# A change to a kernel

A Trainium2 kernel in raw Bass. Each change is traced through the code before it is run; then its result is given, and at the end why.

## The inputs

From the reference program:

~~~python
kernel_name = 'mk_perceiver_d1_seqx_r2_e246e9'
~~~

The reference program's inputs, by name, type and shape:

~~~text
x: float32 [8, 64, 512]
ctx_1024: float32 [8, 1601, 512]
L0_xattn_Wq: float32 [512, 512]
L0_xattn_bq: float32 [512]
L0_xattn_Wk: float32 [512, 512]
L0_xattn_bk: float32 [512]
L0_xattn_Wv: float32 [512, 512]
L0_xattn_bv: float32 [512]
L0_xattn_Wo: float32 [512, 512]
L0_xattn_bo: float32 [512]
L0_attn_Wk: float32 [512, 64]
L0_attn_Wv: float32 [512, 64]
L0_attn_Wq: float32 [8, 512, 64]
L0_attn_Wp: float32 [512, 512]
L0_attn_bp: float32 [512]
L0_ffn_rW: float32 [512, 8]
L0_ffn_rb: float32 [8]
L0_ffn_W1: float32 [8, 512, 2048]
L0_ffn_b1: float32 [8, 2048]
L0_ffn_W2: float32 [8, 2048, 512]
L0_ffn_b2: float32 [8, 512]
L0_ffn_sW1: float32 [2, 512, 2048]
L0_ffn_sb1: float32 [2, 2048]
L0_ffn_sW2: float32 [2, 2048, 512]
L0_ffn_sb2: float32 [2, 512]
~~~

## The kernel

This version passes the check below. Parts that the changes do not touch are left out, as marked.

~~~python
from contextlib import ExitStack
import concourse.bass as bass
from concourse import mybir
F32 = mybir.dt.float32
F32R = mybir.dt.float32r
BF16 = mybir.dt.bfloat16
U32 = mybir.dt.uint32
I32 = mybir.dt.int32
ALU = mybir.AluOpType
ACT = mybir.ActivationFunctionType
AX = mybir.AxisListType
P = 128
D = 512
NB = 8
NQ = 64
SKV = 1601
PARTS = [(0, 256), (256, 256), (512, 256), (768, 256), (1024, 256), (1280, 321)]
NPT = len(PARTS)
WID = 322
EPS = 1e-5
XSCALE = float(32) ** -0.5
ASCALE = float(512) ** -0.5
NE = 8
HID = 2048
NPART = NPT * NB
PER = 13
NCH = PER * NB
VR = 4
TR = 4
NR = 8
NBLK = 15
NSH = 16
NDIR = 7
NSLOT = NCH + 2 * NSH + 1
ROUTE = NCH + 15
PLACE = ROUTE + 2
STEPS = ((0, "w"), (2, "turn"), (3, "q"), (4, "kv"), (5, "sc"), (8, "pt"), (11, "pr"), (13, "t3"), (14, "g"))
LAST_TILE = (0, 1, 2, 3, 4, 5, 5, 6, 7, 8, 8, 9, 10, 11, 12)
def first(i):
    return PER * (i // NPT) + 2 * (i % NPT)
def chunks_of(i):
    return 3 if i % NPT == NPT - 1 else 2
def width(i):
    return PARTS[i % NPT][1]
def chunk(n):
    b, r = divmod(n, PER)
    q = min(r // 2, NPT - 1)
    k = r - 2 * q
    return b * NPT + q, k, min(P, PARTS[q][1] - k * P)
# ... lines 50 to 60 left out
def ending(slot, lag):
    b, r = divmod(slot - (PER - 1) - lag, PER)
    return b if r == 0 and 0 <= b < NB else None
def finished(slot):
    den, nrm = [], []
    for b in range(NB):
        lag = slot - PER * b - (PER - 1)
        last = b == NB - 1
        if lag == (2 if last else 3):
            den.append(b)
            if last:
                nrm.append((b, 0, 4))
        if lag == 4 and not last:
            nrm += [(b, 0, 2), (b, 2, 2)]
    return den, nrm
def normalised_by(b):
    return 6 * b + (3 if b == NB - 1 else 6)
def slot_of(t, d):
    if t == 3:
        return NCH + 2 + LAST_TILE[d]
    if t == 2 and d == 14:
        return NCH
    return 2 * PER * t + 2 * PER + 6 + (9 if d == 10 else d)
def tile(slot, d):
    return next((t for t in range(4) if slot_of(t, d) == slot), None)
def norm(l, t):
    return t if l == 0 else 4 + 2 * t + l - 1
def values_in(slot):
    if slot + 2 < NCH - 3:
        return slot + 2
    return slot if NCH - 3 <= slot < NCH else None
def group(slot):
    if not 0 <= slot < NCH or slot % PER % 2:
        return ()
    return (slot, slot + 1) if slot % PER < PER - 1 else (slot,)
def group_of(n):
    return group(n) or group(n - 1)
def group_before(slot):
    if slot == NCH:
        return group(NCH - 1)
    if not group(slot) or slot == 0:
        return ()
    return group(slot - 2) or group(slot - 1)
# ... lines 104 to 117 left out
def build(nc, x, ctx0, ctx1, ctx2, ctx3, ctx4, ctx5, wq, bq, wk, bk, wv, bv, wo, bo, ak, av, aq, ap_, abp, rw, rb,
# ... lines 119 to 121 left out
    with st:
        def sb(name, shape, dt=F32):
            return st.enter_context(nc.sbuf_tensor(name, shape, dt))
        bank = [st.enter_context(nc.psum_tensor(f"bank{i}", [P, 512], F32)) for i in range(2)]
        sc = st.enter_context(nc.psum_tensor("sc", [P, 4, 512], F32))
        bank += [sc[:, i, :] for i in range(4)]
        bank += [st.enter_context(nc.psum_tensor(f"bank{i}", [P, 512], F32)) for i in range(6, 8)]
# ... lines 129 to 132 left out
        xres = sb("xres", [P, 4, D])
        xn = sb("xn", [P, 4, D])
        xT = sb("xT", [P, 4, D])
        stats = sb("stats", [P, 4, 6])
        mv = sb("mv", [P, 4, 2])
        sd = sb("sd", [P, 4])
        rstd = sb("rstd", [P, 4])
        bqt = sb("bqt", [P, 4])
        bqs = sb("bqs", [P, 4])
        bkt = sb("bkt", [P, 4])
        bvt = sb("bvt", [P, 4, 64])
        bot = sb("bot", [P, D])
        bpt = sb("bpt", [P, D])
# ... lines 146 to 195 left out
        def sb1(name, shape, dt=F32):
            return part1.enter_context(nc.sbuf_tensor(name, shape, dt))
        wkh = sb1("wkh", [P, 4, D], F32R)
        wkl = sb1("wkl", [P, 4, D], F32R)
        wvh = sb1("wvh", [P, 4, D], F32R)
        wvl = sb1("wvl", [P, 4, D], F32R)
        cxh = sb1("cxh", [P, 2, 4, WID], F32R)
        cxl = sb1("cxl", [P, 2, 4, WID], F32R)
        ctxt = sb1("ctxt", [P, 4 * WID])
        kk = sb1("kk", [P, 2, 4, WID])
        va = sb1("va", [P, VR, D])
        wqt = sb1("wqt", [P, 4, D])
        wot = wqt
        qc = sb1("qc", [P, 4, D])
        qb = sb1("qb", [P, 2, 4, P])
        tt = sb1("tt", [P, TR, 1024])
        unit = sb1("unit", [P, 32])
        part1.close()
        wkt = tt[:, 0:2, :].rearrange("p a (c n) -> p (a c) n", c=2)
        wvt = qc
        dacc = xn[:, :, :].rearrange("p (a c) n -> p a (c n)", a=2)
        cU = xT[:, 0, :].rearrange("p (a g q) -> p a g q", a=2, g=4)
        rden = xT[:, 1, 0:256]
        cT = xT[:, 2, :].rearrange("p (g q) -> p g q", g=4)
        wsh1, wsl1 = sb("wsh1", [P, 2048], F32R), sb("wsl1", [P, 2048], F32R)
        early_ring = [sb(f"ring{i}", [P, 2048]) for i in range(3, 5)]
        wsh2, wsl2 = sb("wsh2", [P, 2048], F32R), sb("wsl2", [P, 2048], F32R)
        xBh = sb("xBh", [P, 4, 256], F32R)
        xBl = sb("xBl", [P, 4, 256], F32R)
        hh = sb("hh", [P, 4, D], F32R)
        hl = sb("hl", [P, 4, D], F32R)
        iota512 = sb("iota512", [P, D])
        sb("pad0", [P, 312])
        xr = sb("xr", [P, 2, D])
        GT = sb("GT", [P, 2, D], F32R)
        hr = sb("hr", [P, 2, D])
        late_ring = [sb(f"ring{i}", [P, 2048]) for i in range(5, 8)]
        sb("pad1", [P, 32])
        ring = [sb(f"ring{i}", [P, 2048]) for i in range(3)] + early_ring + late_ring
        wsh, wsl = [sb("wsh0", [P, 2048], F32R), wsh1, wsh2], [sb("wsl0", [P, 2048], F32R), wsl1, wsl2]
        xh, xl = (xAh, xBh), (xAl, xBl)
        hg = hr
        hTh = hh[:, :, :].rearrange("p a (b k) -> p (a b) k", b=4)
        hTl = hl[:, :, :].rearrange("p a (b k) -> p (a b) k", b=4)
        yh = xAh[:, 0:2, :].rearrange("p b k -> p (b k)")
# ... lines 241 to 245 left out
        xrows = nc.dram_tensor("xrows", (4 * P, D), F32, kind="Internal").ap()
        table = nc.dram_tensor("table", (NBLK * P, 3), F32, kind="Internal").ap()
        yrows = nc.dram_tensor("yrows", (2 * 4 * P + NBLK * P, D), F32, kind="Internal").ap()
        names = (
            "wk_in wk2_in wv_in wq_in wo_in aq_in ap_in x_in bk_in small_in ctx_in rows_in zero_in table_in tab_in even_in odd_in even_out odd_out yz_in y_in out_in "
            "k_pe v_pe s_pe p_pe d_pe wo_pe xt_pe q_pe xa_pe q2_pe kv_pe s2_pe pt_pe o_pe pr_pe t3_pe gate_pe pos_pe wt_pe tg_pe "
            "b2_pe hu_pe dn_pe ru_pe rd_pe sc_pe end_pe "
            "wkh_act wvh_act ch_act t_act ln_act ex_act rstd_act xt_act q_act qb_act "
            "exp_act xh_act gap_act wT_act ge_act wh_act rg_act yh_act "
            "pad_dve eps_dve iota_dve ones_dve wkl_dve wvl_dve cl_dve bqs_dve xr_dve proj_read f_dve "
            "cr_dve bn_dve xn_dve xa_dve xt_dve sm_dve nrm_dve xl_dve rt_dve hd_dve "
            "zero_dve wide_dve wl_dve xg_dve gt_dve rh_dve yl_dve add_dve last_dve sum_dve "
            "const_pool mask_pool iota_pool qz_pool unit_pool cl_pool da_pool k2_pool bp_pool wide_pool xa_pool nm_pool xl_pool"
        ).split()
        s = {n: st.enter_context(nc.semaphore(n)) for n in names}
        ring_in = [st.enter_context(nc.semaphore(f"ring{i}_in")) for i in range(NR)]
        b1_in = [st.enter_context(nc.semaphore(f"b1_{k}_in")) for k in range(NBLK)]
        pj = [bank[0], bank[1]]
        uses = projections()
# ... lines 265 to 267 left out
        def up_bank(s_):
            return bank[2 + s_ % 2] if s_ else bank[6]
        def unit_shared(s_, kind):
            return 2 * (s_ // 2) + kind
        def unit_routed(k, q, kind):
            return 32 + 8 * k + 4 * kind + q
        def unit_split(m):
            return m if m < 32 else unit_routed(*divmod(m - 32, 4), 1)
        def slot(n):
            return n % NR
        def ring_value(n):
            return 16 * (n // NR + 1)
        def key_bank(i, g):
            return pj[use["k", i, g] % 2] if i else bank[(0, 1, 4, 5)[g]]
        RT_DIFF, RT_SEL8, RT_W, RT_INT, RT_POS, RT_PAY, RT_TAB = 9, 13, 20, 36, 38, 46, 47
        def weights_of(buffer, g, h):
            c0 = 512 * (h // 2) + 128 * g + 64 * (h % 2)
            return buffer[:, c0:c0 + 64]
        def score_bank(n, hb):
            return sc[:, 2 * (n - group_of(n)[0]) + hb, :]
        def ctx_views(i):
            n, u = width(i), i % 2
            return (ctxt[:, 0:4 * n].rearrange("p (c k) -> p c k", c=4), cxh[:, u, :, 0:n], cxl[:, u, :, 0:n])
        def wait_rows(e, l, t):
            if t < 3:
                e.wait_ge(s["xa_pool"], 2 * t + l)
            else:
                e.wait_ge(s["xa_dve"], l)
        def sync(e):
            def load_ctx(i):
                n = width(i)
                e.dma_start(ctxt[:, 0:4 * n], ctxs[i % NPT][i // NPT]).then_inc(s["ctx_in"], 16)
# ... lines 300 to 311 left out
            def store_rows(t):
                wait_rows(e, 2, t)
                e.dma_start(xrows[P * t:P * t + P, :], xa[:]).then_inc(s["rows_in"], 16)
            def load_shared(n):
                e_, r = divmod(n % 16, 8)
                q, kind = divmod(r, 2)
                e.dma_start(ring[slot(n)][:], (w1, w2)[kind][8 + e_, q]).then_inc(ring_in[slot(n)], 16)
# ... lines 319 to 324 left out
            for n in range(NCH):
                for i in range(3, NPART):
                    if first(i - 2) - 2 == n:
                        e.wait_ge(s["cl_pool"], i - 1)
                        load_ctx(i)
                if n == 3:
                    e.wait_ge(s["zero_dve"], 2)
                    e.dma_start(table.rearrange("(p k) c -> p (k c)", p=P),
                                blank[:, :, :].rearrange("p k c -> p (k c)")).then_inc(s["zero_in"], 16)
                    e.wait_ge(s["k2_pool"], 1)
                    e.dma_start(yrows[0:8 * P, :].rearrange("(p a) (b c) -> p (a b) c", p=P, b=2),
                                K2[:, :, :].rearrange("p a k -> p (a k)").unsqueeze(1).to_broadcast([P, 16, 256])
                                ).then_inc(s["yz_in"], 16)
                if n == NCH - 12:
                    for m in range(3):
                        load_shared(m)
                t = tile(n, 0)
                if t is not None:
                    e.wait_ge(s["wo_pe"], t + 1)
                    e.dma_start(wqt[:], aq).then_inc(s["aq_in"], 16)
                t = tile(n, 3)
                if t is not None:
# ... lines 347 to 354 left out
            def wait_slot(n):
                m = n - NR
                if m < 32:
                    e.wait_ge(s["wl_dve"], m + 1)
                else:
                    k, r = divmod(m - 32, 8)
                    kind, q = divmod(r, 4)
                    if kind == 0:
                        e.wait_ge(s["ru_pe"], 4 * k + q + 1)
                    else:
                        e.wait_ge(s["wl_dve"], 32 + 4 * k + q + 1)
            e.wait_ge(s["v_pe"], NCH)
            for n in range(3, 5):
                load_shared(n)
            e.wait_ge(s["p_pe"], NCH)
            e.wait_ge(s["da_pool"], NCH)
            for n in range(5, 8):
                load_shared(n)
# ... lines 373 to 385 left out
            def load_block(k):
                ex = e.value_load(kint[0:1, k:k + 1], min_val=0, max_val=7)
                e.dma_start(b1r[:, k, :], b1[ex]).then_inc(b1_in[k], 16)
                for kind in (0, 1):
                    for q in range(4):
                        n = unit_routed(k, q, kind)
                        wait_slot(n)
                        e.dma_start(ring[slot(n)][:], (w1, w2)[kind][ex, q]).then_inc(ring_in[slot(n)], 16)
            def load_rest(k):
                if k < NBLK:
                    with e.If(blocks > k):
                        load_block(k)
                        load_rest(k + 1)
# ... lines 399 to 410 left out
        def pool(e):
# ... lines 412 to 426 left out
            e.affine_select(out=tri[:], in_=tri[:], compare_op=ALU.is_ge, fill=0.0, base=-1, pattern=[[1, P]],
                            channel_multiplier=-1).then_inc(s["iota_pool"], 1)
            e.wait_ge(s["iota_pool"], 2)
            e.iota(iotai[:, 0:P], pattern=[[1, P]], base=0, channel_multiplier=0).then_inc(s["iota_pool"], 1)
            e.wait_ge(s["iota_pool"], 3)
            e.iota(iotai[:, P:P + 120], pattern=[[1, 15], [0, 8]], base=0,
                   channel_multiplier=0).then_inc(s["iota_pool"], 1)
            e.wait_ge(s["iota_pool"], 4)
            e.iota(toki[:], pattern=[[P, 4]], base=0, channel_multiplier=1).then_inc(s["iota_pool"], 1)
            e.wait_ge(s["iota_pool"], 5)
            e.iota(iotai[:, 248:248 + NBLK], pattern=[[1, NBLK]], base=2 * 4 * P,
                   channel_multiplier=NBLK).then_inc(s["iota_pool"], 1)
            e.wait_ge(s["iota_pool"], 6)
            e.memset(qb[:], 0.0).then_inc(s["qz_pool"], 1)
            e.memset(unit[:], 1.0).then_inc(s["unit_pool"], 1)
            def context_lo(i):
                src, hi, lo = ctx_views(i)
                e.wait_ge(s["ch_act"], i + 1)
                e.tensor_tensor(lo, src, hi.bitcast(F32), ALU.subtract).then_inc(s["cl_pool"], 1)
            def sums(n):
                kn, w, y = chunk(n)[2], n % TR, (n // PER) % 2
                e.wait_ge(s["f_dve"], 2 * n + 2)
                if n:
                    e.wait_ge(s["da_pool"], n)
                if n % PER == 0:
                    if n >= 2 * PER:
                        e.wait_ge(s["d_pe"], n // PER - 1)
                    else:
                        e.wait_ge(s["q_pe"], 4)
                    e.tensor_copy(dacc[0:kn, y, :], tt[0:kn, w, :]).then_inc(s["da_pool"], 1)
                else:
                    e.tensor_tensor(dacc[0:kn, y, :], dacc[0:kn, y, :], tt[0:kn, w, :],
                                    ALU.add).then_inc(s["da_pool"], 1)
            def biased(t):
                wait_rows(e, 1, t)
                e.tensor_tensor(xres[:, t, :], xres[:, t, :], bpt[:], ALU.add).then_inc(s["bp_pool"], 1)
            def rows(l, t):
                e.wait_ge(s["rstd_act"], 2 * norm(l, t) + 2)
                if l == 1 and t:
                    e.wait_ge(s["rows_in"], 16 * t)
                e.tensor_scalar(xa[:], xres[:, t, :], mv[:, t, 0:1], rstd[:, t:t + 1], ALU.subtract,
                                ALU.mult).then_inc(s["xa_pool"], 1)
            def attention_scaled(t):
                e.wait_ge(s["nrm_dve"], t + 1)
                e.tensor_tensor(smv, smv, rs[:].unsqueeze(2).to_broadcast([P, 8, 64]), ALU.mult).then_inc(s["nm_pool"], 1)
            def split_lo(t):
                c = slice(P * (t % 2), P * (t % 2) + P)
                e.wait_ge(s["xh_act"], t + 1)
                e.tensor_tensor(xl[t // 2][:, :, c], xaT[:], xh[t // 2][:, :, c].bitcast(F32),
                                ALU.subtract).then_inc(s["xl_pool"], 1)
            e.memset(K2[:], 0.0).then_inc(s["k2_pool"], 1)
            context_lo(1)
            for n in range(NCH + 3):
                if 1 <= n < NCH + 1:
                    sums(n - 1)
                if tile(n, 1) is not None and tile(n, 1) < 3:
                    rows(1, tile(n, 1))
                if tile(n, 3) is not None and tile(n, 3) < 3:
                    biased(tile(n, 3))
# ... lines 486 to 488 left out
                    rows(2, tile(n, 12))
                if tile(n, 14) is not None and tile(n, 14) < 3:
                    split_lo(tile(n, 14))
                for i in range(2, NPART):
                    if first(i - 1) - 2 == n - 1:
                        context_lo(i)
            biased(3)
            e.wait_ge(s["wo_pe"], 4)
            e.iota(iotaw, pattern=[[1, D]], base=0, channel_multiplier=0).then_inc(s["wide_pool"], 1)
            e.wait_ge(s["rt_dve"], RT_PAY)
            e.wait_ge(s["zero_in"], 16)
            for n_ in range(2):
                for t in range(4):
# ... lines 502 to 515 left out
            def fetch_rest(k):
                if k < NBLK:
                    with e.If(blocks > k - 1):
                        fetch(k)
                        fetch_rest(k + 1)
            def store(k):
                e.wait_ge(s["yh_act"], k + 1)
                if k == 0:
                    e.wait_ge(s["yz_in"], 16)
                e.indirect_dma_start(yrows, bass.IndirectOffsetOnAxis(ap=tabi[:, 1, k:k + 1], axis=0), yr[:, k % 2, :],
                                     None).then_inc(s[("even_out", "odd_out")[k % 2]], 16)
# ... lines 527 to 533 left out
        def pe(e):
            def warm(n, dst):
                for _ in range(n):
                    e.matmul(dst[:, 0:P], ones[:], ones[:], start=True, stop=True, skip_group_check=True)
            def take(*what):
                u = use[what]
                if u >= 2:
                    e.wait_ge(s["proj_read"], u - 1)
                return pj[u % 2]
# ... lines 543 to 562 left out
            def keys(i, g):
                u, n = i % 2, width(i)
                n += n % 2
                dst = take("k", i, g)
                if g == 0:
                    e.wait_ge(s["ch_act"], i + 1)
                    e.wait_ge(s["cl_pool"], i)
                for c in range(4):
                    for x_, (a, b) in enumerate(three):
                        m = e.matmul(dst[:, 0:n], (wkh, wkl)[a][:, c, g * P:(g + 1) * P], (cxh, cxl)[b][:, u, c, 0:n],
                                     start=(c == 0 and x_ == 0), stop=(c == 3 and x_ == 2))
                m.then_inc(s["k_pe"], 1)
            def values(n):
                i, k, kn = chunk(n)
                u = i % 2
                dst = take("v", n)
                if n == 0:
                    e.wait_ge(s["wvl_dve"], 1)
                for c in range(4):
                    for x_, (a, b) in enumerate(three):
                        m = e.matmul(dst[0:kn, :], (cxh, cxl)[a][:, u, c, k * P:k * P + kn], (wvh, wvl)[b][:, c, :],
                                     start=(c == 0 and x_ == 0), stop=(c == 3 and x_ == 2))
                m.then_inc(s["v_pe"], 1)
            def scores(n):
                i, k, kn = chunk(n)
                u, b = i % 2, i // NPT
                if n % PER == 0:
                    e.wait_ge(s["qb_act"], 4 * b + 4)
                if n >= 2:
                    e.wait_ge(s["f_dve"], 2 * group_of(n)[0])
                else:
                    e.wait_ge(s["q_act"], 4)
                for g in range(4):
                    if k == 0:
                        e.wait_ge(s["proj_read"], use["k", i, g] + 1)
                    for j in range(2):
                        r = slice(64 * j, 64 * j + 64)
                        m = e.matmul(score_bank(n, j)[0:kn, P * g:P * g + P], kk[r, u, g, k * P:k * P + kn],
                                     qb[r, b % 2, g, :], start=True, stop=True)
                m.then_inc(s["s_pe"], 1)
            def weighted(n):
                kn, b = chunk(n)[2], n // PER
                head, tail = n % PER == 0, n % PER == PER - 1
                e.wait_ge(s["proj_read"], use["v", n] + 1)
                e.wait_ge(s["f_dve"], 2 * n + 2)
                if head and b >= 2:
                    e.wait_ge(s["cr_dve"], normalised_by(b - 2))
                for g in range(4):
                    for h in range(4):
                        m = e.matmul(pob[b % 2][32 * h:32 * h + 32, 64 * g:64 * g + 64],
                                     va[0:kn, n % VR, P * g + 32 * h:P * g + 32 * h + 32],
                                     weights_of(tt[0:kn, n % TR, :], g, h), start=(head and g == 0),
                                     stop=(tail and g == 3), skip_group_check=True)
                m.then_inc(s["p_pe"], 1)
# ... lines 617 to 635 left out
            def turn(t, dst):
                e.wait_ge(s["xn_dve"], t + 1)
                for c in range(4):
                    m = e.transpose(dst[:, c * P:(c + 1) * P], xn[:, t, c * P:(c + 1) * P], ident[:])
                m.then_inc(s["xt_pe"], 1)
            def gate(t):
                dst = take("g", t)
                e.wait_ge(s["proj_read"], use["t3", t] + 1)
                for c in range(4):
                    m = e.matmul(dst[:, 0:8], xaT[:, c, :], rwt[:, c, :], start=(c == 0), stop=(c == 3))
                m.then_inc(s["gate_pe"], 1)
            def turn_third(t):
                dst = take("t3", t)
                wait_rows(e, 2, t)
                for c in range(4):
                    m = e.transpose(dst[:, c * P:(c + 1) * P], xa[:, c * P:(c + 1) * P], ident[:])
                m.then_inc(s["t3_pe"], 1)
            def turn_rows(t):
                dst = take("turn", t)
                wait_rows(e, 1, t)
                for c in range(4):
                    m = e.transpose(dst[:, c * P:(c + 1) * P], xa[:, c * P:(c + 1) * P], ident[:])
                m.then_inc(s["xa_pe"], 1)
# ... lines 659 to 702 left out
            def self_output(t):
                dst = take("pr", t)
                e.wait_ge(s["proj_read"], use["o", t, 1] + 1)
                e.wait_ge(s["ap_in"], 16 * (t + 1))
                for hp in range(4):
                    m = e.matmul(dst[:], oT[:, P * hp:P * hp + P], wqt[:, hp, :], start=(hp == 0), stop=(hp == 3))
                m.then_inc(s["pr_pe"], 1)
# ... lines 710 to 777 left out
            def turn_weights():
                e.wait_ge(s["rt_dve"], RT_W)
                for t in range(4):
                    m = e.matmul(bank[1][32 * t:32 * t + 32, 0:P], wts[:, t, :], ident[:], start=True, stop=True)
                m.then_inc(s["wt_pe"], 1)
            def output_biases():
                e.wait_ge(s["wT_act"], 1)
                for t in range(4):
                    r = slice(32 * t, 32 * t + 10)
                    m = e.matmul(bank[4 + t][:], wT[r, :], b2t[r, :], start=False, stop=True, skip_group_check=True)
                m.then_inc(s["b2_pe"], 1)
# ... lines 789 to 848 left out
            def scattered(signal):
                for t in range(4):
                    for x_, y_ in enumerate((yh, yl)):
                        m = e.matmul(bank[4 + t][:], GT[:, 0, P * t:P * t + P], y_, start=False, stop=True,
                                     skip_group_check=True)
                    if signal == "end_pe" or t == 3:
                        m.then_inc(s[signal], 1)
# ... lines 856 to 892 left out
            def rest(k):
                if k < NBLK:
                    with e.If(blocks > k):
                        routed(k)
                        rest(k + 1)
# ... lines 898 to 902 left out
        def act(e):
            def context_hi(i):
                src, hi, lo = ctx_views(i)
                e.wait_ge(s["ctx_in"], 16 * (i + 1))
                if i == 0:
                    e.wait_ge(s["pad_dve"], 4)
                if i >= 2:
                    e.wait_ge(s["k_pe"], 4 * (i - 2) + 4)
                    e.wait_ge(s["v_pe"], first(i - 2) + chunks_of(i - 2))
                e.copy(hi, src).then_inc(s["ch_act"], 1)
            def queries(b, h):
                r, c0 = slice(32 * h, 32 * h + 32), 64 * (h % 2)
                if b == 0 and h == 0:
                    e.wait_ge(s["q_act"], 4)
                    e.wait_ge(s["qz_pool"], 1)
                if b >= 2 and h == 0:
                    e.wait_ge(s["s_pe"], PER * (b - 1))
                e.copy(qb[r, b % 2, :, c0:c0 + 64], qc[r, :, 64 * b:64 * b + 64]).then_inc(s["qb_act"], 1)
            def root(l, t):
                e.wait_ge(s["bn_dve"], 2 * norm(l, t) + 2)
                e.activation(sd[:, t:t + 1], mv[:, t, 1:2], ACT.Ln, bias=epsb[:, 0:1]).then_inc(s["rstd_act"], 1)
                e.wait_ge(s["rstd_act"], 2 * norm(l, t) + 1)
                e.activation(rstd[:, t:t + 1], sd[:, t:t + 1], ACT.Exp, scale=-0.5).then_inc(s["rstd_act"], 1)
            def turned(t, src):
                e.wait_ge(s["xt_pe"], t + 1)
                e.copy(xT[:, :, t * P:(t + 1) * P],
                       src[:].rearrange("p (c k) -> p c k", c=4)).then_inc(s["xt_act"], 1)
            def exponentials(t, half):
                e.wait_ge(s["sm_dve"], 2 * t + 2)
                for a in range(4 * half, 4 * half + 4):
                    m = e.activation(smv[:, a, :], smv[:, a, :], ACT.Exp, bias=mx[:, a:a + 1],
                                     accum_out=rs[:, a:a + 1])
                m.then_inc(s["exp_act"], 1)
            def split_hi(t):
                e.wait_ge(s["proj_read"], use["t3", t] + 1)
                if t == 2:
                    e.wait_ge(s["v_pe"], NCH)
                e.copy(xh[t // 2][:, :, P * (t % 2):P * (t % 2) + P], xaT[:]).then_inc(s["xh_act"], 1)
            def weights_hi(m):
# ... lines 942 to 947 left out
                wait_weights(e, m)
                e.copy(wsh[m % 3][:], ring[slot(un)][:]).then_inc(s["wh_act"], 1)
            def gelu(s_):
                e.wait_ge(s["hu_pe"], s_ + 1)
                if s_ >= 2:
                    e.wait_ge(s["hd_dve"], 2 * (s_ - 2) + 2)
                for i in range(2):
                    m = e.activation(hr[:, s_ % 2, 256 * i:256 * i + 256], up_bank(s_)[:, 256 * i:256 * i + 256],
                                     ACT.Gelu, bias=b1s[:, s_ % NSH // 8, 2 * (s_ % 8) + i:2 * (s_ % 8) + i + 1])
                m.then_inc(s["ge_act"], 1)
            e.preload_act_table_set("natural_log_exp_and_others")
            e.wait_ge(s["wk_in"], 16)
            e.copy(wkh[:, 0:2, :], wkt[:, 0:2, :]).then_inc(s["wkh_act"], 1)
            context_hi(0)
            e.wait_ge(s["wk2_in"], 16)
            e.copy(wkh[:, 2:4, :], wkt[:, 2:4, :]).then_inc(s["wkh_act"], 1)
            e.wait_ge(s["eps_dve"], 1)
            for t in range(4):
                root(0, t)
            turned(0, bank[2])
            turned(2, bank[6])
            e.wait_ge(s["wv_in"], 16)
            e.copy(wvh[:], wvt[:]).then_inc(s["wvh_act"], 1)
            context_hi(1)
            e.wait_ge(s["bqs_dve"], 1)
            e.wait_ge(s["wvl_dve"], 1)
            for g in range(4):
                e.wait_ge(s["q_pe"], g + 1)
                e.activation(qc[:, g, :], bank[(6, 7, 2, 3)[g]][:], ACT.Identity, bias=bqs[:, g:g + 1],
                             scale=XSCALE).then_inc(s["q_act"], 1)
            for h in range(4):
                queries(0, h)
            for n in range(NSLOT):
                for m in group(n):
                    kn = chunk(m)[2]
                    if m >= TR:
                        e.wait_ge(s["da_pool"], m - TR + 1)
                        e.wait_ge(s["p_pe"], m - TR + 1)
                    e.wait_ge(s["s_pe"], m + 1)
                    for hb in range(2):
                        e.activation(tt[0:kn, m % TR, 512 * hb:512 * hb + 512], score_bank(m, hb)[0:kn, :], ACT.Relu,
                                     scale=-1.0).then_inc(s["t_act"], 1)
                for m in group(n):
                    w, kn = m % TR, chunk(m)[2]
                    for hb in range(2):
                        r = slice(512 * hb, 512 * hb + 512)
                        e.wait_ge(s["t_act"], 2 * m + hb + 1)
                        e.activation(tt[0:kn, w, r], tt[0:kn, w, r], ACT.Ln, bias=1.0).then_inc(s["ln_act"], 1)
                    for hb in range(2):
                        r = slice(512 * hb, 512 * hb + 512)
                        e.wait_ge(s["ln_act"], 2 * m + hb + 1)
                        e.activation(tt[0:kn, w, r], tt[0:kn, w, r], ACT.Exp, scale=-1.0).then_inc(s["ex_act"], 1)
                for i in range(2, NPART):
                    if first(i - 1) - 2 == n:
                        context_hi(i)
                b, h = divmod(n + 5, PER)
                if 0 < b < NB and h < 4:
                    queries(b, h)
                if tile(n, 0) is not None:
                    root(1, tile(n, 0))
                for half in range(2):
                    if tile(n, 5 + half) is not None and tile(n, 5 + half) < 3:
                        exponentials(tile(n, 5 + half), half)
                if tile(n, 11) is not None:
# ... lines 1012 to 1060 left out
            def rest(k):
                if k < NBLK:
                    with e.If(blocks > k):
                        routed(k)
                        rest(k + 1)
# ... lines 1066 to 1068 left out
        def wait_weights(e, m):
            f = m - 3
            if f < 0:
                return
            if f < 32:
                e.wait_ge(s["dn_pe" if f % 2 else "hu_pe"], 2 * (f // 2) + 2)
            else:
                e.wait_ge(s["rd_pe"], f - 31)
        def vector(e):
            def keys(i, g):
                u, n = i % 2, width(i)
                e.wait_ge(s["k_pe"], 4 * i + g + 1)
                if i == 0 and g == 0:
                    e.wait_ge(s["bk_in"], 16)
                if i >= 2 and g == 0:
                    e.wait_ge(s["s_pe"], first(i - 2) + chunks_of(i - 2))
                e.tensor_scalar(kk[:, u, g, 0:n], key_bank(i, g)[:, 0:n], bkt[:, g:g + 1], None,
                                ALU.add).then_inc(s["proj_read"], 1)
            def values(n):
                kn = chunk(n)[2]
                e.wait_ge(s["v_pe"], n + 1)
                if n >= VR:
                    e.wait_ge(s["p_pe"], n - VR + 1)
                e.tensor_copy(va[0:kn, n % VR, :], pj[use["v", n] % 2][0:kn, :]).then_inc(s["proj_read"], 1)
            def weights(n, hb):
                kn = chunk(n)[2]
                t_ = tt[0:kn, n % TR, 512 * hb:512 * hb + 512]
                e.wait_ge(s["ex_act"], 2 * n + hb + 1)
                e.scalar_tensor_tensor(t_, score_bank(n, hb)[0:kn, :], 0.0, t_, ALU.max,
                                       ALU.add).then_inc(s["f_dve"], 1)
            def stats_of(l, t):
                e.bn_stats(stats[:, t, :], xres[:, t, :]).then_inc(s["bn_dve"], 1)
                e.wait_ge(s["bn_dve"], 2 * norm(l, t) + 1)
                e.bn_aggr(mv[:, t, :], stats[:, t, :]).then_inc(s["bn_dve"], 1)
            def rows(l, t):
                e.wait_ge(s["rstd_act"], 2 * norm(l, t) + 2)
                if l == 1:
                    e.wait_ge(s["rows_in"], 16 * t)
                e.tensor_scalar(xa[:] if l else xn[:, t, :], xres[:, t, :], mv[:, t, 0:1], rstd[:, t:t + 1],
                                ALU.subtract, ALU.mult).then_inc(s["xa_dve" if l else "xn_dve"], 1)
            def turned(t, src):
                e.wait_ge(s["xt_pe"], t + 1)
                e.tensor_copy(xT[:, :, t * P:(t + 1) * P],
                              src[:].rearrange("p (c k) -> p c k", c=4)).then_inc(s["xt_dve"], 1)
            def rows_turned(t):
                e.wait_ge(s["xa_pe"], t + 1)
                e.wait_ge(s["xl_pool"], t)
                e.tensor_copy(pT, pj[use["turn", t] % 2][:]).then_inc(s["proj_read"], 1)
            def self_queries(t):
                e.wait_ge(s["q2_pe"], t + 1)
                e.tensor_copy(Q2[:].rearrange("p (b h t) -> p b h t", b=2, h=4),
                              pj[use["q", t] % 2][:].rearrange("p (h b t) -> p b h t", b=2, h=4)).then_inc(s["proj_read"], 1)
# ... lines 1121 to 1128 left out
                e.tensor_copy(V2[:], src[:, P:2 * P]).then_inc(s["proj_read"], 1)
# ... lines 1130 to 1140 left out
            def softmax(t):
                e.wait_ge(s["exp_act"], 2 * t + 2)
                e.reciprocal(rs[:], rs[:]).then_inc(s["nrm_dve"], 1)
                if t == 3:
                    e.wait_ge(s["nrm_dve"], t + 1)
                    e.tensor_tensor(smv, smv, rs[:].unsqueeze(2).to_broadcast([P, 8, 64]),
                                    ALU.mult).then_inc(s["nrm_dve"], 1)
            def attention_turned(t):
                e.wait_ge(s["pt_pe"], t + 1)
                e.tensor_copy(pT, pj[use["pt", t] % 2][:]).then_inc(s["proj_read"], 1)
            def attended(t, b):
                ov = oT[:].rearrange("p (h b t) -> p h b t", h=4, b=2)
                e.wait_ge(s["o_pe"], 2 * t + b + 1)
                src = pj[use["o", t, b] % 2][:, 0:256].rearrange("p (h t) -> p h t", h=4)
                e.tensor_copy(ov[:, :, b, :], src).then_inc(s["proj_read"], 1)
            def self_output(t):
                e.wait_ge(s["pr_pe"], t + 1)
                e.wait_ge(s["bp_pool"], t + 1)
                e.tensor_tensor(xres[:, t, :], pj[use["pr", t] % 2][:], xres[:, t, :],
                                ALU.add).then_inc(s["proj_read"], 1)
            def third_turned(t):
                e.wait_ge(s["t3_pe"], t + 1)
                e.tensor_copy(pT, pj[use["t3", t] % 2][:]).then_inc(s["proj_read"], 1)
            def split_lo(t):
                c = slice(P * (t % 2), P * (t % 2) + P)
                e.wait_ge(s["xh_act"], t + 1)
                e.tensor_tensor(xl[t // 2][:, :, c], xaT[:], xh[t // 2][:, :, c].bitcast(F32),
                                ALU.subtract).then_inc(s["xl_dve"], 1)
            def gated(t):
                e.wait_ge(s["gate_pe"], t + 1)
                e.tensor_tensor(gates[:, t, :], pj[use["g", t] % 2][:, 0:8], rbt[:], ALU.add).then_inc(s["proj_read"], 1)
            def weights_split(m):
                e.wait_ge(s["wh_act"], m + 1)
                e.tensor_tensor(wsl[m % 3][:], ring[slot(unit_split(m))][:], wsh[m % 3][:].bitcast(F32),
                                ALU.subtract).then_inc(s["wl_dve"], 1)
# ... lines 1176 to 1185 left out
            def denominators(b):
                e.wait_ge(s["d_pe"], b + 1)
                if b:
                    e.wait_ge(s["cr_dve"], normalised_by(b - 1))
                e.tensor_copy(rden, pj[use["d", b] % 2][:, 0:256]).then_inc(s["proj_read"], 1)
            def normalised(b, g, n):
                y, c0 = b % 2, 6 * b + 3 * (g // 2)
                gs = slice(g, g + n)
                rd = rden[:, 64 * g:64 * (g + n)].rearrange("p (g q) -> p g q", g=n)
                e.wait_ge(s["proj_read"], use["d", b] + 1)
                e.wait_ge(s["p_pe"], PER * b + PER)
                e.reciprocal(rd, rd).then_inc(s["cr_dve"], 1)
                e.wait_ge(s["cr_dve"], c0 + 1)
                if b >= 2:
                    e.wait_ge(s["wo_pe"], b // 2)
                sums = pob[y][:, 0:256].rearrange("p (g q) -> p g q", g=4)
                e.tensor_tensor(cU[:, y, gs, :], sums[:, gs, :], rd, ALU.mult).then_inc(s["cr_dve"], 1)
                e.wait_ge(s["cr_dve"], c0 + 2)
                e.tensor_tensor(cT[:, gs, 64 * y:64 * y + 64], cU[:, y, gs, :], bvt[:, gs, :],
                                ALU.add).then_inc(s["cr_dve"], 1)
            def output(t):
                e.wait_ge(s["wo_pe"], t + 1)
                e.tensor_tensor(xres[:, t, :], pj[use["w", t] % 2][:], xres[:, t, :],
                                ALU.add).then_inc(s["proj_read"], 1)
            e.memset(ones[:], 1.0).then_inc(s["ones_dve"], 1)
            for t_ in (cxh, cxl):
                for u in range(2):
                    e.memset(t_[:, u, :, 321:322].bitcast(F32), 0.0).then_inc(s["pad_dve"], 1)
            e.memset(epsb[:], EPS).then_inc(s["eps_dve"], 1)
            src, hi, lo = ctx_views(0)
            for c in range(2):
                e.wait_ge(s["wkh_act"], c + 1)
                e.tensor_tensor(wkl[:, 2 * c:2 * c + 2, :], wkt[:, 2 * c:2 * c + 2, :],
                                wkh[:, 2 * c:2 * c + 2, :].bitcast(F32), ALU.subtract).then_inc(s["wkl_dve"], 1)
                if c == 0:
                    e.wait_ge(s["ch_act"], 1)
                    e.tensor_tensor(lo, src, hi.bitcast(F32), ALU.subtract).then_inc(s["cl_dve"], 1)
            e.wait_ge(s["x_in"], 16)
            for t in range(4):
# ... lines 1225 to 1232 left out
            e.wait_ge(s["wvh_act"], 1)
            e.tensor_tensor(wvl[:], wvt[:], wvh[:].bitcast(F32), ALU.subtract).then_inc(s["wvl_dve"], 1)
            e.wait_ge(s["small_in"], 224)
            e.tensor_scalar(bqs[:], bqt[:], XSCALE, None, ALU.mult).then_inc(s["bqs_dve"], 1)
            for t in range(4):
                e.tensor_tensor(xres[:, t, :], xres[:, t, :], bot[:], ALU.add).then_inc(s["xr_dve"], 1)
            e.wait_ge(s["iota_pool"], 6)
            e.tensor_copy(iota8[:], iotai[:, 0:8]).then_inc(s["iota_dve"], 1)
            e.memset(blank[:], 0.0).then_inc(s["zero_dve"], 1)
            e.wait_ge(s["zero_dve"], 1)
            e.tensor_copy(blank[:, :, 2], iotai[:, 248:248 + NBLK]).then_inc(s["zero_dve"], 1)
            e.tensor_copy(kio[:], iotai[:, P:P + 120].rearrange("p (k e) -> p k e", e=8)).then_inc(s["iota_dve"], 1)
            values(0)
            values(1)
            count = [0]
            def step(instruction):
                instruction.then_inc(s["rt_dve"], 1)
                count[0] += 1
                e.wait_ge(s["rt_dve"], count[0])
            def experts_chosen():
                e.wait_ge(s["proj_read"], use["g", 3] + 1)
                for t in range(4):
                    step(e.max(top[:, t, :], gates[:, t, :]))
# ... lines 1256 to 1296 left out
            def placed():
                step(e.tensor_copy(gsi[:], gs[:]))
                step(e.tensor_copy(pay[:, :, :, 0], toki[:].unsqueeze(1).to_broadcast([P, 2, 4])))
                for n_ in range(2):
                    step(e.tensor_copy(pay[:, n_, :, 1], pr[:, :, 2 + n_]))
                    step(e.tensor_scalar(pay[:, n_, :, 2], pay[:, n_, :, 0], 4.0 * P * n_, None, ALU.add))
            def listed():
                e.wait_ge(s["tab_in"], 16)
                step(e.tensor_copy(tabi[:], tab[:, :, 0:3:2].rearrange("p k c -> p c k")))
                e.wait_ge(s["wide_pool"], 1)
                e.wait_ge(s["pr_pe"], 4)
                e.tensor_copy(iota512[:], iotaw).then_inc(s["wide_dve"], 1)
                e.wait_ge(s["wide_dve"], 1)
            def added(t, src):
                e.tensor_tensor(xres[:, t, :], xres[:, t, :], src, ALU.add).then_inc(s["add_dve"], 1)
            def selection(k):
                if k > NDIR:
                    e.wait_ge(s["sc_pe"], k - NDIR)
                e.tensor_scalar(GT[:, 0, :], iota512[:], tab[:, k, 0:1], None, ALU.is_equal).then_inc(s["gt_dve"], 1)
            def fetched(k):
                y = k % 2
                e.wait_ge(s["tg_pe"], k + 1)
                if k >= 2:
                    e.wait_ge(s["ru_pe"], 4 * (k - 2) + 4)
                e.tensor_copy(xg[:, y, :, :],
                              bank[3 if k else 1][:].rearrange("p (c k) -> p c k", c=4)).then_inc(s["xg_dve"], 1)
            for n in range(NSLOT):
# ... lines 1324 to 1374 left out
                    weights(m, 0)
                    weights(m, 1)
                for i, g in late:
                    keys(i, g)
                for b, g, m in finished(n)[1]:
                    normalised(b, g, m)
                if n == NCH - 4:
                    weights_split(0)
                if NCH <= n < NCH + 2 * NSH:
                    hidden(n - NCH)
                    if n - NCH + 2 < 32:
                        weights_split(n - NCH + 2)
                if n == ROUTE:
# ... lines 1388 to 1428 left out
            def rest(k):
                if k < NBLK:
                    with e.If(blocks > k):
                        routed(k)
                        rest(k + 1)
# ... lines 1434 to 1447 left out
def kernel(**inputs):
# ... lines 1449 to 1453 left out
    def rows(w):
        return c(w.reshape(4, P, -1).transpose(1, 0, 2))
    def spread(v):
        return c(np.broadcast_to(v.reshape(1, -1), (P, v.size)))
# ... lines 1458 to 1484 left out
    args = {k: nc.dram_tensor("in_" + k, v.shape, mybir.dt.from_np(v.dtype), kind="ExternalInput").ap()
            for k, v in arrays.items()}
    o = nc.dram_tensor("out_0", (4, P, D), F32, kind="ExternalOutput").ap()
# ... lines 1488 to 1491 left out
~~~

## The check

Each version is built for the chip and then run in the instruction-level simulator with its race detector on. The run must end, and the outputs must be finite and agree with the reference within bounds. A version can fail by a data race, a semaphore race, a deadlock, NaN or inf, wrong values, a read of memory that it has not written, or a refusal by the build. The simulator fills memory that was never written with NaN and refuses most reads of bytes that still belong to an earlier tile.

## Change 1, to the kernel above

~~~diff
--- before.py
+++ after.py
@@ -136,6 +136,7 @@
         stats = sb("stats", [P, 4, 6])
         mv = sb("mv", [P, 4, 2])
         sd = sb("sd", [P, 4])
+        own = sb("own", [P, 2])
         rstd = sb("rstd", [P, 4])
         bqt = sb("bqt", [P, 4])
         bqs = sb("bqs", [P, 4])
@@ -202,14 +203,16 @@
         cxh = sb1("cxh", [P, 2, 4, WID], F32R)
         cxl = sb1("cxl", [P, 2, 4, WID], F32R)
         ctxt = sb1("ctxt", [P, 4 * WID])
-        kk = sb1("kk", [P, 2, 4, WID])
+        kh = sb1("kh", [P, 2, 4, WID], F32R)
+        kl = sb1("kl", [P, 2, 4, WID], F32R)
         va = sb1("va", [P, VR, D])
+        unit = sb1("unit", [P, 32])
         wqt = sb1("wqt", [P, 4, D])
         wot = wqt
         qc = sb1("qc", [P, 4, D])
-        qb = sb1("qb", [P, 2, 4, P])
+        qh = sb1("qh", [P, 2, 4, P], F32R)
+        ql = sb1("ql", [P, 2, 4, P], F32R)
         tt = sb1("tt", [P, TR, 1024])
-        unit = sb1("unit", [P, 32])
         part1.close()
         wkt = tt[:, 0:2, :].rearrange("p a (c n) -> p (a c) n", c=2)
         wvt = qc
@@ -222,16 +225,17 @@
         wsh2, wsl2 = sb("wsh2", [P, 2048], F32R), sb("wsl2", [P, 2048], F32R)
         xBh = sb("xBh", [P, 4, 256], F32R)
         xBl = sb("xBl", [P, 4, 256], F32R)
+        ring2 = sb("ring2", [P, 2048])
         hh = sb("hh", [P, 4, D], F32R)
         hl = sb("hl", [P, 4, D], F32R)
-        iota512 = sb("iota512", [P, D])
-        sb("pad0", [P, 312])
+        hr = sb("hr", [P, 2, D])
+        sb("pad0", [P, 360])
         xr = sb("xr", [P, 2, D])
         GT = sb("GT", [P, 2, D], F32R)
-        hr = sb("hr", [P, 2, D])
+        ring1 = sb("ring1", [P, 2048])
+        iota512 = sb("iota512", [P, D])
         late_ring = [sb(f"ring{i}", [P, 2048]) for i in range(5, 8)]
-        sb("pad1", [P, 32])
-        ring = [sb(f"ring{i}", [P, 2048]) for i in range(3)] + early_ring + late_ring
+        ring = [sb("ring0", [P, 2048]), ring1, ring2] + early_ring + late_ring
         wsh, wsl = [sb("wsh0", [P, 2048], F32R), wsh1, wsh2], [sb("wsl0", [P, 2048], F32R), wsl1, wsl2]
         xh, xl = (xAh, xBh), (xAl, xBl)
         hg = hr
@@ -250,12 +254,12 @@
             "wk_in wk2_in wv_in wq_in wo_in aq_in ap_in x_in bk_in small_in ctx_in rows_in zero_in table_in tab_in even_in odd_in even_out odd_out yz_in y_in out_in "
             "k_pe v_pe s_pe p_pe d_pe wo_pe xt_pe q_pe xa_pe q2_pe kv_pe s2_pe pt_pe o_pe pr_pe t3_pe gate_pe pos_pe wt_pe tg_pe "
             "b2_pe hu_pe dn_pe ru_pe rd_pe sc_pe end_pe "
-            "wkh_act wvh_act ch_act t_act ln_act ex_act rstd_act xt_act q_act qb_act "
+            "wkh_act wvh_act ch_act t_act ln_act ex_act rstd_act xt_act q_act qh_act "
             "exp_act xh_act gap_act wT_act ge_act wh_act rg_act yh_act "
-            "pad_dve eps_dve iota_dve ones_dve wkl_dve wvl_dve cl_dve bqs_dve xr_dve proj_read f_dve "
+            "pad_dve eps_dve iota_dve ones_dve wkl_dve wvl_dve cl_dve bqs_dve xr_dve proj_read f_dve kh_dve ql_dve mk_dve "
             "cr_dve bn_dve xn_dve xa_dve xt_dve sm_dve nrm_dve xl_dve rt_dve hd_dve "
             "zero_dve wide_dve wl_dve xg_dve gt_dve rh_dve yl_dve add_dve last_dve sum_dve "
-            "const_pool mask_pool iota_pool qz_pool unit_pool cl_pool da_pool k2_pool bp_pool wide_pool xa_pool nm_pool xl_pool"
+            "const_pool mask_pool iota_pool unit_pool cl_pool da_pool k2_pool bp_pool wide_pool xa_pool nm_pool xl_pool"
         ).split()
         s = {n: st.enter_context(nc.semaphore(n)) for n in names}
         ring_in = [st.enter_context(nc.semaphore(f"ring{i}_in")) for i in range(NR)]
@@ -336,8 +340,10 @@
                                 K2[:, :, :].rearrange("p a k -> p (a k)").unsqueeze(1).to_broadcast([P, 16, 256])
                                 ).then_inc(s["yz_in"], 16)
                 if n == NCH - 12:
-                    for m in range(3):
-                        load_shared(m)
+                    load_shared(0)
+                if n == NCH - 8:
+                    e.wait_ge(s["ql_dve"], 2 * NB)
+                    load_shared(1)
                 t = tile(n, 0)
                 if t is not None:
                     e.wait_ge(s["wo_pe"], t + 1)
@@ -363,6 +369,8 @@
                         e.wait_ge(s["ru_pe"], 4 * k + q + 1)
                     else:
                         e.wait_ge(s["wl_dve"], 32 + 4 * k + q + 1)
+            e.wait_ge(s["s_pe"], NCH)
+            load_shared(2)
             e.wait_ge(s["v_pe"], NCH)
             for n in range(3, 5):
                 load_shared(n)
@@ -437,7 +445,6 @@
             e.iota(iotai[:, 248:248 + NBLK], pattern=[[1, NBLK]], base=2 * 4 * P,
                    channel_multiplier=NBLK).then_inc(s["iota_pool"], 1)
             e.wait_ge(s["iota_pool"], 6)
-            e.memset(qb[:], 0.0).then_inc(s["qz_pool"], 1)
             e.memset(unit[:], 1.0).then_inc(s["unit_pool"], 1)
             def context_lo(i):
                 src, hi, lo = ctx_views(i)
@@ -587,7 +594,7 @@
                 i, k, kn = chunk(n)
                 u, b = i % 2, i // NPT
                 if n % PER == 0:
-                    e.wait_ge(s["qb_act"], 4 * b + 4)
+                    e.wait_ge(s["ql_dve"], 2 * b + 2)
                 if n >= 2:
                     e.wait_ge(s["f_dve"], 2 * group_of(n)[0])
                 else:
@@ -595,10 +602,11 @@
                 for g in range(4):
                     if k == 0:
                         e.wait_ge(s["proj_read"], use["k", i, g] + 1)
-                    for j in range(2):
-                        r = slice(64 * j, 64 * j + 64)
-                        m = e.matmul(score_bank(n, j)[0:kn, P * g:P * g + P], kk[r, u, g, k * P:k * P + kn],
-                                     qb[r, b % 2, g, :], start=True, stop=True)
+                    for x_, (k_, q_) in enumerate(((kh, qh), (kl, qh), (kh, ql))):
+                        for j in range(2):
+                            r = slice(64 * j, 64 * j + 64)
+                            m = e.matmul(score_bank(n, j)[0:kn, P * g:P * g + P], k_[r, u, g, k * P:k * P + kn],
+                                         q_[r, b % 2, g, :], start=(x_ == 0), stop=(x_ == 2))
                 m.then_inc(s["s_pe"], 1)
             def weighted(n):
                 kn, b = chunk(n)[2], n // PER
@@ -910,14 +918,14 @@
                     e.wait_ge(s["k_pe"], 4 * (i - 2) + 4)
                     e.wait_ge(s["v_pe"], first(i - 2) + chunks_of(i - 2))
                 e.copy(hi, src).then_inc(s["ch_act"], 1)
-            def queries(b, h):
-                r, c0 = slice(32 * h, 32 * h + 32), 64 * (h % 2)
-                if b == 0 and h == 0:
+            def queries(b, x_):
+                if b == 0 and x_ == 0:
                     e.wait_ge(s["q_act"], 4)
-                    e.wait_ge(s["qz_pool"], 1)
-                if b >= 2 and h == 0:
+                    e.wait_ge(s["mk_dve"], 5)
+                if b >= 2 and x_ == 0:
                     e.wait_ge(s["s_pe"], PER * (b - 1))
-                e.copy(qb[r, b % 2, :, c0:c0 + 64], qc[r, :, 64 * b:64 * b + 64]).then_inc(s["qb_act"], 1)
+                e.activation(qh[:, b % 2, :, 64 * x_:64 * x_ + 64], qc[:, :, 64 * b:64 * b + 64], ACT.Identity,
+                             scale=own[:, x_:x_ + 1]).then_inc(s["qh_act"], 1)
             def root(l, t):
                 e.wait_ge(s["bn_dve"], 2 * norm(l, t) + 2)
                 e.activation(sd[:, t:t + 1], mv[:, t, 1:2], ACT.Ln, bias=epsb[:, 0:1]).then_inc(s["rstd_act"], 1)
@@ -951,6 +959,8 @@
                 e.wait_ge(s["hu_pe"], s_ + 1)
                 if s_ >= 2:
                     e.wait_ge(s["hd_dve"], 2 * (s_ - 2) + 2)
+                elif s_ == 0:
+                    e.wait_ge(s["p_pe"], NCH)
                 for i in range(2):
                     m = e.activation(hr[:, s_ % 2, 256 * i:256 * i + 256], up_bank(s_)[:, 256 * i:256 * i + 256],
                                      ACT.Gelu, bias=b1s[:, s_ % NSH // 8, 2 * (s_ % 8) + i:2 * (s_ % 8) + i + 1])
@@ -975,8 +985,8 @@
                 e.wait_ge(s["q_pe"], g + 1)
                 e.activation(qc[:, g, :], bank[(6, 7, 2, 3)[g]][:], ACT.Identity, bias=bqs[:, g:g + 1],
                              scale=XSCALE).then_inc(s["q_act"], 1)
-            for h in range(4):
-                queries(0, h)
+            for x_ in range(2):
+                queries(0, x_)
             for n in range(NSLOT):
                 for m in group(n):
                     kn = chunk(m)[2]
@@ -1000,9 +1010,9 @@
                 for i in range(2, NPART):
                     if first(i - 1) - 2 == n:
                         context_hi(i)
-                b, h = divmod(n + 5, PER)
-                if 0 < b < NB and h < 4:
-                    queries(b, h)
+                b, x_ = divmod(n + 5, PER)
+                if 0 < b < NB and x_ < 2:
+                    queries(b, x_)
                 if tile(n, 0) is not None:
                     root(1, tile(n, 0))
                 for half in range(2):
@@ -1082,8 +1092,11 @@
                     e.wait_ge(s["bk_in"], 16)
                 if i >= 2 and g == 0:
                     e.wait_ge(s["s_pe"], first(i - 2) + chunks_of(i - 2))
-                e.tensor_scalar(kk[:, u, g, 0:n], key_bank(i, g)[:, 0:n], bkt[:, g:g + 1], None,
-                                ALU.add).then_inc(s["proj_read"], 1)
+                e.tensor_scalar(kh[:, u, g, 0:n], key_bank(i, g)[:, 0:n], bkt[:, g:g + 1], None,
+                                ALU.add).then_inc(s["kh_dve"], 1)
+                e.wait_ge(s["kh_dve"], 4 * i + g + 1)
+                e.scalar_tensor_tensor(kl[:, u, g, 0:n], key_bank(i, g)[:, 0:n], bkt[:, g:g + 1],
+                                       kh[:, u, g, 0:n].bitcast(F32), ALU.add, ALU.subtract).then_inc(s["proj_read"], 1)
             def values(n):
                 kn = chunk(n)[2]
                 e.wait_ge(s["v_pe"], n + 1)
@@ -1096,6 +1109,11 @@
                 e.wait_ge(s["ex_act"], 2 * n + hb + 1)
                 e.scalar_tensor_tensor(t_, score_bank(n, hb)[0:kn, :], 0.0, t_, ALU.max,
                                        ALU.add).then_inc(s["f_dve"], 1)
+            def queries_lo(b, x_):
+                e.wait_ge(s["qh_act"], 2 * b + x_ + 1)
+                e.scalar_tensor_tensor(ql[:, b % 2, :, 64 * x_:64 * x_ + 64], qc[:, :, 64 * b:64 * b + 64],
+                                       own[:, x_:x_ + 1], qh[:, b % 2, :, 64 * x_:64 * x_ + 64].bitcast(F32), ALU.mult,
+                                       ALU.subtract).then_inc(s["ql_dve"], 1)
             def stats_of(l, t):
                 e.bn_stats(stats[:, t, :], xres[:, t, :]).then_inc(s["bn_dve"], 1)
                 e.wait_ge(s["bn_dve"], 2 * norm(l, t) + 1)
@@ -1211,6 +1229,10 @@
             for t_ in (cxh, cxl):
                 for u in range(2):
                     e.memset(t_[:, u, :, 321:322].bitcast(F32), 0.0).then_inc(s["pad_dve"], 1)
+            e.memset(own[:], 0.0).then_inc(s["mk_dve"], 1)
+            e.wait_ge(s["mk_dve"], 1)
+            for h in range(4):
+                e.memset(own[32 * h:32 * h + 32, h % 2:h % 2 + 1], 1.0).then_inc(s["mk_dve"], 1)
             e.memset(epsb[:], EPS).then_inc(s["eps_dve"], 1)
             src, hi, lo = ctx_views(0)
             for c in range(2):
@@ -1242,6 +1264,8 @@
             e.wait_ge(s["zero_dve"], 1)
             e.tensor_copy(blank[:, :, 2], iotai[:, 248:248 + NBLK]).then_inc(s["zero_dve"], 1)
             e.tensor_copy(kio[:], iotai[:, P:P + 120].rearrange("p (k e) -> p k e", e=8)).then_inc(s["iota_dve"], 1)
+            for x_ in range(2):
+                queries_lo(0, x_)
             values(0)
             values(1)
             count = [0]
@@ -1378,6 +1402,9 @@
                     keys(i, g)
                 for b, g, m in finished(n)[1]:
                     normalised(b, g, m)
+                b, x_ = divmod(n + 4, PER)
+                if 0 < b < NB and x_ < 2:
+                    queries_lo(b, x_)
                 if n == NCH - 4:
                     weights_split(0)
                 if NCH <= n < NCH + 2 * NSH:
~~~

### Trace

1. Hunks in order.
- `own` [P,2] added (8 bytes).
- Part1: `kk` becomes `kh`, `kl` (F32R); `qb` becomes `qh`, `ql` (F32R); `unit` moves before `wqt`.
- Overlay: `ring2` before `hh`, `hr` after `hl`, `pad0` 360 floats, `ring1` and `iota512` after `GT`, `pad1` gone.
- Semaphores: `qb_act` becomes `qh_act`; `kh_dve`, `ql_dve`, `mk_dve` added; `qz_pool` gone.
- SP: unit 0 stays at NCH-12, unit 1 moves to NCH-8 behind `ql_dve`, unit 2 after the loop behind `s_pe`.
- Pool: memset of `qb` removed.
- PE: scores become three F32R terms and wait `ql_dve`.
- ACT: `queries` writes `qh` scaled by `own`; `gelu(0)` waits `p_pe`.
- DVE: `keys` writes `kh` then `kl`; `queries_lo` added; `own` filled.

2. New part1 bytes per partition, from its base: wkh, wkl, wvh, wvl to 32768; cxh to 43072; cxl to 53376; ctxt to 58528; kh to 68832; kl to 79136; va to 87328; unit to 87456; wqt to 95648; qc to 103840; qh to 107936; ql to 112032; tt to 128416.
After `part1.close()`, if allocation resumes at that base: wsh1, wsl1, ring3, ring4 to 32768; wsh2, wsl2 to 49152; xBh, xBl to 57344; ring2 to 65536; hh to 73728; hl to 81920; hr to 86016; pad0 to 87456; xr to 91552; GT to 95648; ring1 to 103840; iota512 to 105888; ring5 to 114080; ring6 to 122272; ring7 to 130464; ring0 to 138656; wsh0, wsl0 to 155040.
The old end was 154976, so growth is 64 bytes plus `own`. The total cannot be formed, since lines 146 to 195 are left out; growth is small. Semaphores grow by two, from about 134, under the 256 on the core, of which some are reserved.

3. Does each ring buffer wait for what it now covers?
- ring0 starts at 130464, above tt's end at 128416, so the unguarded load is safe.
- ring1 is exactly qc. `e.wait_ge(s["ql_dve"], 2 * NB)` is 16; increments are 2 for b=0 and 14 for b=1..7, in all 16. Each `queries_lo` waited `qh_act`, so ACT's reads of qc are covered too.
- ring2 covers the tail of ctxt and most of kh. `s_pe` = 104 follows all score reads; scores follow `proj_read` from the kl write, which follows the kh write. The ctxt reads are covered by the waits on `ch_act` and `cl_pool` in PE `keys`.
- ring5 covers the second qh half, ql and the tt head; ring6 and ring7 cover tt. Their loads follow `p_pe` and `da_pool` at NCH. PE matmuls complete in program order by the Trainium skill's TensorE page, and scores of a chunk precede its weighted sum through `f_dve`. Closed.

4. Other overlays. hr covers va bytes 81920–86016. Does ACT write it while PE reads va? `elif s_ == 0: e.wait_ge(s["p_pe"], NCH)` orders the first write; gelu(1) follows in the same ACT stream.
hh covers kh and kl; hl covers kl and the first va bytes. `hidden` is left out; its input hr is produced by gelu, and its conversion of that data depends on `ge_act`, behind `p_pe` = 104, which covers both PE read streams.
iota512 is qh half 0, last used by b=6; `listed` waits `pr_pe` 4, a tile-3 event after those scores. xr and GT again cover wqt exactly. unit lies inside pad0, which nobody writes.

5. Could the wait in gelu(0) be circular? `weighted(103)` needs `f_dve` 208, from `weights(103)`, needing ACT's slot-103 exponentials. gelu(0) belongs to the shared phase after them. On DVE the printed body puts `weights` before `hidden`. PE's exact slot for weighted is left out, but it cannot use shared hidden values before gelu produces them. No cycle is visible.
SP's later load of unit 2 needs only `s_pe`; ACT's slot-103 group needs that same event. The wsh2 overlay on cxh already demands the last values reads before weights_hi(2), whose lines are left out. No printed cycle.

6. Queries by hand. own column h%2 gets ones on rows 32h..32h+31: column 0 rows 0–31 and 64–95, column 1 the others. `qh[:, b%2, :, 64x:64x+64]` is therefore qc on matching heads and zero elsewhere, all bytes written without the memset. The removed `qz_pool` wait had no other purpose.
`mk_dve` reaches 1+4=5 and ACT waits 5 at b=0. DVE's own read of `own` follows `qh_act`, which follows that wait. The memsets over the zero fill wait `mk_dve` 1.
`ql = qc*own - qh`, operands all SBUF starting at partition 0, shapes [P,4,64].

7. Reuse of query slots, middle trip b=3. ACT at n=34 waits `s_pe` 26, so scores of b=1 have finished reading half 1; those scores waited `ql_dve` 4, so DVE's reads of qh also finished. DVE at n=35 waits `qh_act` 7, inheriting the order for ql. Last trip b=7: ACT at 86, 87; DVE at 87, 88.
PE scores(39) waits `ql_dve` 8, produced by DVE slot 36. It already waits `f_dve` 78, which needs weights(38), later on DVE. The new wait therefore creates no cycle there.
At b=0, `queries_lo` precedes `values(0)`. It needs q_act, which needs q_pe, bqs and wvl, all earlier on DVE. PE's opening order is left out; with q in banks 6, 7, 2, 3 rather than `pj`, and values(1) needing only uses before values(0), nothing printed makes q wait on DVE values(0). This stays a small residue.

8. Keys. First trip i=0,g=0: kh write raises `kh_dve` to 1, wait is 1, then kl = (psum + bias) - kh raises `proj_read`. Last: i=47,g=3 waits 192 of 192. One count of `proj_read` per use is kept, and it comes after both PSUM reads. kl has one PSUM tensor input, which the Trainium skill permits for VectorE; bias is a pointer scalar.
Reuse at i≥2 waits `s_pe` for i-2 before kh, and kl follows in order, so both are covered.

9. Scores on PE. For each g, term order is hi·hi, lo·hi, hi·lo, with j=0 and j=1 in separate banks. Does `start` at g+1 destroy g? The Trainium skill says first_mm clears bits of the bank, not data; group g has already stopped, so its sum survives. No two groups are open in one bank. Row tiles 0 and 64 write different banks, so the row-tile collision is absent. Both operands are F32R written by rounding engine outputs; moving count is 128; stationary width 65 on the last chunk matches what `values` uses in F32R. hi/lo terms lose only lo·lo, so precision is kept.

10. Weighing. The riskiest new access is `hr` over `va`, closed by `e.wait_ge(s["p_pe"], NCH)`; next is ring1 over qc, closed by `ql_dve` 16. No printed line yields a fault; left-out opening order and space total leave a modest doubt. The forecast is a pass.

Verdict before the run: it passes the check (chance of passing: 82 in 100).

### Result

The version passed the check. It also gave the right result on a Trainium2 chip.

## Why change 1 passed

A near version failed with a data race:

~~~text
RaceCondition: Serialization hazard (Pool instruction with Q7 core 2 reading SBUF partitions 32-47 then Pool instruction with Q7 core 0 reading SBUF partitions 32-47): the earlier instruction is Pool instruction #21 and engine Pool is only synchronized with Pool instructions through #18 when the current instruction issues; two Q7 cores both reading, or both writing, the same 16 SBUF partitions at the same time can corrupt data and hang the Pool engine (seen on trn2 hardware). Make the Pool engine wait for the earlier instruction's completion before it issues the current one.
Earlier instruction:
[cut]
~~~

From that version to this one (the hunks that bear on the fault; 8 others are left out):

~~~diff
--- before.py
+++ after.py
@@ -484,15 +482,6 @@
                 e.tensor_tensor(xl[t // 2][:, :, c], xaT[:], xh[t // 2][:, :, c].bitcast(F32),
                                 ALU.subtract).then_inc(s["xl_pool"], 1)
-            def queries_lo(b, h):
-                r, c0 = slice(32 * h, 32 * h + 32), 64 * (h % 2)
-                e.wait_ge(s["qh_act"], 4 * b + h + 1)
-                if b == 0 and h == 0:
-                    e.wait_ge(s["qz_pool"], 2)
-                e.tensor_tensor(ql[r, b % 2, :, c0:c0 + 64], qc[r, :, 64 * b:64 * b + 64],
-                                qh[r, b % 2, :, c0:c0 + 64].bitcast(F32), ALU.subtract).then_inc(s["ql_pool"], 1)
             e.memset(K2[:], 0.0).then_inc(s["k2_pool"], 1)
             context_lo(1)
-            for h in range(4):
-                queries_lo(0, h)
             for n in range(NCH + 3):
                 if 1 <= n < NCH + 1:
@@ -511,7 +500,4 @@
                     if first(i - 1) - 2 == n - 1:
                         context_lo(i)
-                b, h = divmod(n + 4, PER)
-                if 0 < b < NB and h < 4:
-                    queries_lo(b, h)
             biased(3)
             e.wait_ge(s["wo_pe"], 4)
@@ -609,5 +595,5 @@
                 u, b = i % 2, i // NPT
                 if n % PER == 0:
-                    e.wait_ge(s["ql_pool"], 4 * b + 4)
+                    e.wait_ge(s["ql_dve"], 2 * b + 2)
                 if n >= 2:
                     e.wait_ge(s["f_dve"], 2 * group_of(n)[0])
@@ -1124,4 +1110,9 @@
                 e.scalar_tensor_tensor(t_, score_bank(n, hb)[0:kn, :], 0.0, t_, ALU.max,
                                        ALU.add).then_inc(s["f_dve"], 1)
+            def queries_lo(b, x_):
+                e.wait_ge(s["qh_act"], 2 * b + x_ + 1)
+                e.scalar_tensor_tensor(ql[:, b % 2, :, 64 * x_:64 * x_ + 64], qc[:, :, 64 * b:64 * b + 64],
+                                       own[:, x_:x_ + 1], qh[:, b % 2, :, 64 * x_:64 * x_ + 64].bitcast(F32), ALU.mult,
+                                       ALU.subtract).then_inc(s["ql_dve"], 1)
             def stats_of(l, t):
                 e.bn_stats(stats[:, t, :], xres[:, t, :]).then_inc(s["bn_dve"], 1)
@@ -1270,4 +1265,6 @@
             e.tensor_copy(blank[:, :, 2], iotai[:, 248:248 + NBLK]).then_inc(s["zero_dve"], 1)
             e.tensor_copy(kio[:], iotai[:, P:P + 120].rearrange("p (k e) -> p k e", e=8)).then_inc(s["iota_dve"], 1)
+            for x_ in range(2):
+                queries_lo(0, x_)
             values(0)
             values(1)
@@ -1406,4 +1403,7 @@
                 for b, g, m in finished(n)[1]:
                     normalised(b, g, m)
+                b, x_ = divmod(n + 4, PER)
+                if 0 < b < NB and x_ < 2:
+                    queries_lo(b, x_)
                 if n == NCH - 4:
                     weights_split(0)
~~~

The low half of each query head is the exposed place. The near version computed it on Pool in quarters: `ql[r, b % 2, :, c0:c0 + 64]` with `r` = `slice(32 * h, 32 * h + 32)`. The settled fact is that a Pool instruction counts its Q7 cores from its operand's start partition, so at h=1 core 0 takes partitions 32-47. An instruction starting at partition 0 gives those partitions to core 2. The deciding rule is the message's: two cores must not both read the same 16 partitions while Pool has not waited for the earlier instruction.

The likely pair is `context_lo(1)`, which reads all 128 partitions, then `queries_lo(0, 1)`. The printed near lines put no Pool wait on `cl_pool` between them; the wait on `qh_act` does not order Pool behind `context_lo(1)`.

This version moves `queries_lo` to the Vector engine with `ql[:, b % 2, :, 64 * x_:64 * x_ + 64]`, all partitions at once, masked by `own[:, x_:x_ + 1]`. The Q7 rule no longer reaches it, and the printed Pool compute operands all start at partition 0. The kernel before the change had no low half of the queries and no such Pool instruction. In the new place `qh_act` at 2b+x_+1 orders the read of `qh`, and PE waits for `ql_dve` at 2b+2.

The trace in hindsight. The forecast was right. Steps 6 and 7 decided it for the queries: masked writes over all partitions from partition 0, and counts such as `qh_act` 7 and `ql_dve` 8 at b=3, which recount. Steps 2 to 4 closed the overlays; their byte sums recount, 155040 against 154976. One phrase in step 7 is wrong: of `q_pe`, bqs and wvl, only bqs and wvl are raised on DVE, while `q_pe` is raised by PE, whose opening order is left out. 

The trace never asked why the subtraction sits on the Vector engine, or what Q7 cores do at start partitions other than 0, so the near version's hazard went unseen. Steps 5 and 7 rested partly on left-out PE and DVE order; the pass settles the doubt about the opening order, and with the run on the chip the doubt about space.

To carry over. When work on 32-partition slices is put on Pool beside full-partition Pool instructions, count the Q7 cores from each operand's start partition and check that Pool waits for the earlier instruction wherever two different cores touch the same 16 partitions.
